# A change to a kernel

A Trainium2 kernel in raw Bass. Each change is traced through the code before it is run; then its result is given, and at the end why.

## The inputs

From the reference program:

~~~python
kernel_name = 'mk_gnn_ffn_d1_gnn_r32_f92a8b'
_drawn_inputs = setup_inputs
def setup_inputs(seed: int=0):
    np.random.seed(seed)
    _w = jnp.asarray
    def _rec_inputs():
        import jax
        import jax.numpy as jnp
        _gk = jax.random.key(seed)
        x = -0.0003019 + 1 * jax.random.normal(jax.random.fold_in(_gk, 1), (10000, 1024), jnp.float32)
        src = jax.random.randint(jax.random.fold_in(_gk, 2), (5000,), 0, 10000, jnp.int32)
        dst = jnp.minimum((10000 * jax.random.uniform(jax.random.fold_in(_gk, 3), (5000,)) ** 2.0).astype(jnp.int32), 9999)
        _o = jnp.argsort(dst, stable=True)
        src = src[_o]
        dst = dst[_o]
        return (x, src, dst)
    x, src, dst = _rec_inputs()
    def _L0_gnn_setup():
        import jax, jax.numpy as jnp
        import numpy as np
        N = 625
        E = 10000
        D_IN = 1024
        D_OUT = 1024
        key = jax.random.key(seed)
        k1, k2, k3, k4 = jax.random.split(key, 4)
        x = jax.random.normal(k1, (N, D_IN), dtype=jnp.float32)
        edge_index = jax.random.randint(k2, (2, E), 0, N, dtype=jnp.int64)
        W = jax.random.normal(k3, (D_OUT, D_IN), dtype=jnp.float32) * (1.0 / np.sqrt(D_IN))
        b = jax.random.normal(k4, (D_OUT,), dtype=jnp.float32) * 0.01
        return {'x': x, 'edge_index': edge_index, 'W': W, 'b': b}
    _L0_gnn_all = _L0_gnn_setup()
    _L0_gnn_in = {k: v for k, v in _L0_gnn_all.items() if k in ('W', 'b')}
    del _L0_gnn_all
    def _L0_ffn_setup():
        import jax, jax.numpy as jnp
        import numpy as np
        B, S, D = (8, 128, 1024)
        E, R, K = (6, 16, 2)
        key = jax.random.key(seed)
        ks = jax.random.split(key, 9)
        sc = 0.02
        return {'x': jax.random.normal(ks[0], (B, S, D), jnp.float32), 'base_W': jax.random.normal(ks[1], (D, D), jnp.float32) * sc, 'base_b': jax.random.normal(ks[2], (D,), jnp.float32) * sc, 'shared_A': jax.random.normal(ks[3], (R, D), jnp.float32) * sc, 'shared_B': jax.random.normal(ks[4], (D, R), jnp.float32) * sc, 'routed_A': jax.random.normal(ks[5], (E, R, D), jnp.float32) * sc, 'routed_B': jax.random.normal(ks[6], (E, D, R), jnp.float32) * sc, 'router_W': jax.random.normal(ks[7], (E, D), jnp.float32) * sc, 'router_b': jax.random.normal(ks[8], (E,), jnp.float32) * sc}
    _L0_ffn_all = _L0_ffn_setup()
    _L0_ffn_in = {k: v for k, v in _L0_ffn_all.items() if k in ('base_W', 'base_b', 'shared_A', 'shared_B', 'routed_A', 'routed_B', 'router_W', 'router_b')}
    del _L0_ffn_all
    return {'x': x, 'src': src, 'dst': dst, 'L0_gnn_W': _L0_gnn_in['W'], 'L0_gnn_b': _L0_gnn_in['b'], 'L0_ffn_base_W': _L0_ffn_in['base_W'], 'L0_ffn_base_b': _L0_ffn_in['base_b'], 'L0_ffn_shared_A': _L0_ffn_in['shared_A'], 'L0_ffn_shared_B': _L0_ffn_in['shared_B'], 'L0_ffn_routed_A': _L0_ffn_in['routed_A'], 'L0_ffn_routed_B': _L0_ffn_in['routed_B'], 'L0_ffn_router_W': _L0_ffn_in['router_W'], 'L0_ffn_router_b': _L0_ffn_in['router_b']}
def setup_inputs(seed=0):
    import zlib
    import numpy as np
    out = dict(_drawn_inputs(seed))
    spreads = {}
    factors = {'L0_gnn_b': 7.577,
     'L0_ffn_base_b': 4.218,
     'L0_ffn_router_W': 7.87,
     'L0_ffn_router_b': 200.0}
    for name, (base, spread) in spreads.items():
        noise = np.random.default_rng([zlib.crc32(name.encode()), seed]).standard_normal(out[name].shape)
        drawn = base * np.exp(spread * noise) if base else spread * noise
        out[name] = jnp.asarray(drawn.astype(out[name].dtype))
    for name, factor in factors.items():
        out[name] = (out[name] * factor).astype(out[name].dtype)
    return out
~~~

## The kernel

This version passes the check below. Parts that the changes do not touch are left out, as marked.

~~~python
from contextlib import ExitStack
import concourse.bass as bass
from concourse import mybir
F32 = mybir.dt.float32
F32R = mybir.dt.float32r
BF16 = mybir.dt.bfloat16
I32 = mybir.dt.int32
U32 = mybir.dt.uint32
ALU = mybir.AluOpType
ACT = mybir.ActivationFunctionType
AX = mybir.AxisListType
P = 128
N = 10000
D = 1024
E = 5000
TILES = -(-N // P)
NPAD = TILES * P
CHUNKS = -(-E // P)
EPAD = CHUNKS * P
KB = D // P
HALF = 512
EXPERTS, RANK, TOPK = 6, 16, 2
ROUTED = RANK
LOGITS = RANK * (EXPERTS + 1)
HCOLS = LOGITS + EXPERTS
BCOLS = HCOLS + D
CUTS = [0, 380, 760, BCOLS]
KLOW = LOGITS + 1
LN_EPS = 1e-5
GATE_EPS = 1e-6
SPILLW = D + 1
FAR = 20000
ROUNDS, SKIPPED = 4, 2
LANE_SLOTS = TILES * ROUNDS
SLOTS = P * LANE_SLOTS
DEEP = 6
COMPARED = 16
RANK_AT, SCATTER_AT, BASE_AT = 4, 58, 68
class Chain:
    def __init__(self, sem):
        self.sem, self.at = sem, 0
    def link(self, eng, ins):
        self.at += 1
        ins.then_inc(self.sem, 1)
        eng.wait_ge(self.sem, self.at)
class LoopChain:
    def __init__(self, sem, per):
        self.sem, self.per, self.tile, self.at = sem, per, 0, 0
    def start(self, tile):
        self.tile, self.at = tile, 0
    def link(self, eng, ins):
        self.at += 1
        ins.then_inc(self.sem, 1)
        eng.wait_ge(self.sem, self.tile * self.per + self.at)
    def end(self):
        assert self.at == self.per, (self.at, self.per)
class Step:
    def __init__(self, k, q):
        self.k, self.q, self.i = k, q, DEEP * k + q
    def has(self, a):
        return not isinstance(self.i, int) or 0 <= self.i + a < TILES
    def tile(self, a):
        return self.i + a
    def mod(self, a, n):
        return (self.q + a) % n
    def uses(self, a, n):
        return self.k * (DEEP // n) + (self.q + a) // n + 1
def pipeline(eng, body, first, last, ahead):
    a = DEEP
    b = (TILES - ahead) // DEEP * DEEP
    for i in range(first, a):
        body(Step(i // DEEP, i % DEEP))
    with eng.Fori(a // DEEP, b // DEEP) as k:
        for q in range(DEEP):
            body(Step(k, q))
    for i in range(b, last + 1):
        body(Step(i // DEEP, i % DEEP))
# ... lines 78 to 90 left out
PIECES = rank_pieces()
RANK_PARTS = 1 + max(place for step in PIECES for _, _, _, place in step)
def gnn_ffn(nc, x, src, dst, w_t, b, base_t, b_low, router_b, out, deg_dram, spill_dram):
    h_dram = nc.dram_tensor("h_rows", (NPAD + P, D), F32).ap()
    r_dram = nc.dram_tensor("r_rows", (NPAD + P, D), F32).ap()
    slot_dram = nc.dram_tensor("slots", (SLOTS + EPAD, 1), I32).ap()
    with ExitStack() as ctx:
        def sem(name):
            return ctx.enter_context(nc.semaphore(name))
        def bank(name):
            return ctx.enter_context(nc.psum_tensor(name, [P, HALF], F32))
        base = -(-nc.sbuf_base // 64) * 64
        at = [base]
        size = {F32: 4, F32R: 4, I32: 4, U32: 4, BF16: 2}
        def place(name, shape, dt, offset=None):
            n = size[dt]
            for s in shape[1:]:
                n *= s
            here = at[0] if offset is None else offset
            if offset is None:
                at[0] += -(-n // 32) * 32
            return nc.alloc_sbuf_tensor_at(name, shape, dt, offset=here), here
        def sb(name, shape, dt, offset=None):
            return place(name, shape, dt, offset)[0]
        ident = sb("ident", [P, P], F32)
        rb_rows = sb("rb_rows", [P, EXPERTS], F32)
        before = sb("before", [P, EXPERTS, EXPERTS], F32)
        dis = sb("dis", [P, TILES], F32)
        dis2 = sb("dis2", [P, TILES], F32)
        sqd = sb("sqd", [P, TILES], F32)
        neg_half = sb("neg_half", [P, TILES], F32)
        offs = sb("offs", [P, TILES, ROUNDS], I32)
        taken = sb("taken", [P, TILES, SKIPPED], F32)
        row_now = [sb(f"row_now{q}", [P, ROUNDS], U32) for q in range(2)]
        tick = sb("tick", [P, 1], F32)
        tick_pool = sb("tick_pool", [P, 12], F32)
        tick_act = sb("tick_act", [P, 1], F32)
        spill_flag = sb("spill_flag", [1, 1], I32)
        spill_row = sb("spill_row", [P, CHUNKS], U32)
# ... lines 130 to 165 left out
        iota = sb("iota", [P, P], F32)
# ... lines 167 to 200 left out
        rows_end = at[0]
        at[0] = w_at
        acc = [sb(f"acc{q}", [P, D], F32) for q in range(DEEP)]
        z = [sb(f"z{q}", [P, D], F32) for q in range(2)]
        z_hi = [sb(f"z_hi{q}", [P, KB, P], F32R) for q in range(2)]
        z_lo = [sb(f"z_lo{q}", [P, KB, P], F32R) for q in range(2)]
        g = [[sb(f"g{q}{r}", [P, D], F32) for r in range(SKIPPED + 1)] for q in range(2)]
        here = at[0]
        at[0] = w_at + DEEP * 4 * D
        xg = sb("xg", [P, D], F32)
        ug = sb("ug", [P, D], F32)
        spill_diag, spill_ones, same, spill_low = (sb(n, [P, P], F32) for n in (
            "spill_diag", "spill_ones", "same", "spill_low"))
# ... lines 214 to 219 left out
        ctx.enter_context(nc.sbuf_tensor("slab", [P, slab // 4 + 16], F32))
# ... lines 221 to 227 left out
        bl_in = sem("bl_in")
        x_in = [sem(f"x_in{q}") for q in range(5)]
        h_stored = [sem(f"h_stored{q}") for q in range(2)]
        r_stored, zero_stored = sem("r_stored"), sem("zero_stored")
        slots_set, slots_put, slots_in = sem("slots_set"), sem("slots_put"), sem("slots_in")
        r_in = [sem(f"r_in{q}") for q in range(DEEP)]
        g_in = [[sem(f"g_in{q}{r}") for r in range(SKIPPED + 1)] for q in range(2)]
        g_full = [sem(f"g_full{q}") for q in range(2)]
        out_stored = [sem(f"out_stored{q}") for q in range(DEEP)]
        consts, zeroed, ident_ok, half_ok = (sem("consts"), sem("zeroed"), sem("ident_ok"),
                                             sem("half_ok"))
        w_hi_ok, w_lo_ok, rest_hi_ok, rest_lo_ok = (sem("w_hi_ok"), sem("w_lo_ok"),
                                                    sem("rest_hi_ok"), sem("rest_lo_ok"))
        ends_ok, ends_done = sem("ends_ok"), sem("ends_done")
# ... lines 242 to 254 left out
        acc_chain, scale_chain = sem("acc_chain"), sem("scale_chain")
# ... lines 256 to 269 left out
        def rows(t):
            return bass.ds(t * P, P)
        def part(q, v):
            a = HCOLS if v == 0 else 0
            return (bo[q][v][:, a:CUTS[v + 1] - CUTS[v]],
                    slice(CUTS[v] + a - HCOLS, CUTS[v + 1] - HCOLS))
        block = ctx.enter_context(nc.Block())
        @block.sync
        def _(sp):
            def load_x(t):
                sp.dma_start(xn[t % 5][:], x[rows(t), :]).then_inc(x_in[t % 5], 16)
            def load_w(k):
                sp.dma_start(w_raw[:, k, :], w_t[k * P:(k + 1) * P, :]).then_inc(w_in[k], 16)
# ... lines 283 to 293 left out
            load_x(3)
            sp.dma_start(b_rows[:], b.partition_broadcast(P)).then_inc(rows_in, 16)
            load_x(4)
            sp.dma_start(rb_rows[:], router_b.partition_broadcast(P)).then_inc(rows_in, 16)
            sp.dma_start(src_row_i[:], src.partition_broadcast(P)).then_inc(edges_row_in, 16)
            sp.dma_start(bl_raw[:], b_low).then_inc(bl_in, 16)
            sp.wait_ge(consts, 9)
            sp.dma_start(h_dram[NPAD:NPAD + P, :], zeros[:]).then_inc(zero_stored, 16)
            sp.dma_start(r_dram[NPAD:NPAD + P, :], zeros[:]).then_inc(zero_stored, 16)
            sp.dma_start(slot_dram[0:SLOTS, :].rearrange("(p s) a -> p (s a)", p=P),
                         offs[:].rearrange("p t r -> p (t r)")).then_inc(slots_set, 16)
            def store_rows(t):
                sp.wait_ge(h_ok, t + 1)
                sp.dma_start(h_dram[rows(t), :], hrow[t % 2][:]).then_inc(h_stored[t % 2], 16)
                sp.wait_ge(r_ok, t + 1)
                sp.dma_start(r_dram[rows(t), :], xn[t % 5][:]).then_inc(r_stored, 16)
                if t + 5 < TILES:
                    sp.wait_ge(r_stored, 16 * (t + 1))
                    load_x(t + 5)
# ... lines 313 to 328 left out
            def step(s):
                if s.has(-1):
                    t = s.tile(-1)
                    a = s.mod(-1, DEEP)
                    sp.wait_ge(out_ok, 3 * (t + 1))
                    sp.dma_start(out[rows(t), :], acc[a][:]).then_inc(out_stored[a], 16)
                if s.has(5):
                    a = s.mod(5, DEEP)
                    if s.has(-1):
                        sp.wait_ge(out_stored[a], 16 * (s.uses(5, DEEP) - 1))
                    sp.dma_start(acc[a][:], r_dram[rows(s.tile(5)), :]).then_inc(r_in[a], 16)
            sp.wait_ge(rows_ready, 1)
            pipeline(sp, step, -5, TILES, 5)
            for q in range(DEEP):
                sp.wait_ge(out_stored[q], 16 * ((TILES - 1 - q) // DEEP + 1))
            sp.wait_ge(slots_set, 16)
            sp.wait_ge(slots_in, 16)
        @block.gpsimd
        def _(pool):
            def carry_wait(n):
                nc.gpsimd.tensor_tensor(tick_pool[:, n:n + 1], neg_half[:, 0:1],
                                        neg_half[:, 0:1], ALU.mult)
            nc.gpsimd.memset(neg_half[:], -0.5).then_inc(half_ok, 1)
            nc.gpsimd.memset(ident[:], 0.0).then_inc(zeroed, 1)
            pool.wait_ge(zeroed, 1)
            nc.gpsimd.affine_select(out=ident[:], in_=ident[:], compare_op=ALU.not_equal, fill=1.0,
                                    base=0, pattern=[[-1, P]], channel_multiplier=1) \
                .then_inc(ident_ok, 1)
            nc.gpsimd.iota(iota_i[:], pattern=[[1, P]], base=0, channel_multiplier=0) \
                .then_inc(consts, 1)
            nc.gpsimd.iota(lane_i[:], pattern=[[0, 1]], base=0, channel_multiplier=1) \
                .then_inc(consts, 1)
            nc.gpsimd.iota(dump_i[:], pattern=[[P, CHUNKS]], base=SLOTS, channel_multiplier=1) \
                .then_inc(consts, 1)
            nc.gpsimd.iota(offs[:, :, 0:SKIPPED], pattern=[[0, TILES], [0, SKIPPED]], base=FAR,
                           channel_multiplier=0).then_inc(consts, 1)
            nc.gpsimd.iota(offs[:, :, SKIPPED:ROUNDS],
                           pattern=[[0, TILES], [0, ROUNDS - SKIPPED]], base=NPAD,
                           channel_multiplier=1).then_inc(consts, 1)
            nc.gpsimd.memset(zeros[:], 0.0).then_inc(consts, 1)
            nc.gpsimd.memset(hs[:], 1.0).then_inc(consts, 1)
            nc.gpsimd.memset(before[:], 1.0).then_inc(consts, 1)
            nc.gpsimd.memset(rank_parts[:], 0.0).then_inc(consts, 1)
            def rstd(t):
                pool.wait_ge(stats_ok, t + 1)
                nc.gpsimd.tensor_tensor(pw[:], pin[:], neg_half[:, 0:1], ALU.pow) \
                    .then_inc(rstd_ok, 1)
            pool.wait_ge(half_ok, 1)
            rstd(0)
            nc.gpsimd.memset(earlier_of[:], 1.0).then_inc(consts, 1)
            pool.wait_ge(consts, 10)
            rstd(1)
            nc.gpsimd.affine_select(out=earlier_of[:, CHUNKS, :], in_=earlier_of[:, CHUNKS, :],
                                    compare_op=ALU.is_gt, fill=0.0, base=0, pattern=[[-1, P]],
                                    channel_multiplier=1).then_inc(consts, 1)
            nc.gpsimd.affine_select(out=before[:], in_=before[:], compare_op=ALU.is_gt, fill=0.0,
                                    base=0, pattern=[[1, EXPERTS], [-1, EXPERTS]],
                                    channel_multiplier=0).then_inc(consts, 1)
            for t in range(TILES):
                if t == 2:
                    pool.wait_ge(deg_ok, 1)
                    nc.gpsimd.tensor_tensor(dis[:, 0:4], deg[:, 0:4], neg_half[:, 0:4], ALU.pow) \
                        .then_inc(dis_ok, 1)
# ... lines 392 to 396 left out
                if SCATTER_AT <= t < SCATTER_AT + CHUNKS // 5:
                    if t == SCATTER_AT:
                        pool.wait_ge(slots_set, 16)
                        pool.wait_ge(slots_ok, 1)
                        carry_wait(0)
                    for c in range(5 * (t - SCATTER_AT), 5 * (t - SCATTER_AT) + 5):
                        nc.gpsimd.indirect_dma_start(
                            slot_dram, bass.IndirectOffsetOnAxis(ap=slot_u[:, c:c + 1], axis=0),
                            dst_i[:, c:c + 1], None, bounds_check=SLOTS + EPAD - 1,
                            oob_is_err=True).then_inc(slots_put, 16)
            for q in range(2):
                pool.wait_ge(h_stored[q], 16 * ((TILES - 1 - q) // 2 + 1))
            pool.wait_ge(r_stored, 16 * TILES)
            pool.wait_ge(zero_stored, 32)
            pool.wait_ge(slots_in, 16)
            pool.wait_ge(tables_ok, 1)
            spills = pool.value_load(spill_flag[0:1, 0:1], min_val=0, max_val=1)
            with pool.If(spills > 0):
                nc.gpsimd.memset(spill_low[:], 1.0).then_inc(spill_zeroed, 1)
                nc.gpsimd.memset(xg[:], 0.0).then_inc(spill_zeroed, 1)
                pool.wait_ge(spill_zeroed, 2)
                nc.gpsimd.affine_select(out=spill_low[:], in_=spill_low[:], compare_op=ALU.is_gt,
                                        fill=0.0, base=0, pattern=[[-1, P]],
                                        channel_multiplier=1).then_inc(spill_low_ok, 1)
                nc.gpsimd.memset(spill_ones[:], 1.0).then_inc(spill_low_ok, 1)
                with pool.Fori(0, CHUNKS) as c:
                    nc.gpsimd.tensor_copy(row_now[0][:, 0:1], spill_row[:, bass.ds(c, 1)]) \
                        .then_inc(spill_copied, 1)
                    pool.wait_ge(spill_copied, c + 1)
                    carry_wait(1)
                    nc.gpsimd.indirect_dma_start(
                        xg[:], None, h_dram,
                        bass.IndirectOffsetOnAxis(ap=row_now[0][:, 0:1], axis=0),
                        bounds_check=NPAD - 1, oob_is_err=False).then_inc(spill_in, 16)
                    pool.wait_ge(spill_sum_ok, 2 * (c + 1))
                    carry_wait(2)
                    nc.gpsimd.indirect_dma_start(
                        r_dram, bass.IndirectOffsetOnAxis(ap=target[:, 0:1], axis=0), ug[:],
                        None, bounds_check=NPAD + P - 1, oob_is_err=True, compute_op=ALU.add) \
                        .then_inc(spill_added, 16)
                    pool.wait_ge(spill_added, 16 * (c + 1))
            carry_wait(3)
            pool.sem_inc(rows_ready, 1)
            def step(s):
                if s.has(3):
                    q = s.mod(3, 2)
                    pool.wait_ge(g_in[q][SKIPPED], 16 * s.uses(3, 2))
                    carry_wait(4 + 4 * (s.q % 2))
                    nc.gpsimd.indirect_dma_start(
                        g[q][SKIPPED][:], None, h_dram,
                        bass.IndirectOffsetOnAxis(ap=row_now[q][:, ROUNDS - 1:ROUNDS], axis=0),
                        bounds_check=NPAD + P - 1, oob_is_err=True, compute_op=ALU.add) \
                        .then_inc(g_full[q], 16)
                if s.has(2):
                    pool.wait_ge(acc_stats_ok, s.tile(2) + 1)
                    nc.gpsimd.tensor_tensor(pw[:], pin[:], neg_half[:, 0:1], ALU.pow) \
                        .then_inc(acc_rstd_ok, 1)
                if s.has(4):
                    t = s.tile(4)
                    q = s.mod(4, 2)
                    nc.gpsimd.tensor_copy(row_now[q][:], offs[:, bass.ds(t, 1), :]) \
                        .then_inc(row_copied, 1)
                    pool.wait_ge(row_copied, t + 1)
                    carry_wait(5 + 4 * (s.q % 2))
                    for r in (SKIPPED, 0, 1):
                        skips = r < SKIPPED
                        nc.gpsimd.indirect_dma_start(
                            g[q][r][:], None, h_dram,
                            bass.IndirectOffsetOnAxis(ap=row_now[q][:, r:r + 1], axis=0),
                            bounds_check=(NPAD if skips else NPAD + P) - 1,
                            oob_is_err=not skips).then_inc(g_in[q][r], 16)
            pipeline(pool, step, -4, TILES - 3, 5)
        @block.scalar
        def _(act):
            def normalise(t):
                act.wait_ge(x_in[t % 5], 16 * (t // 5 + 1))
                act.wait_ge(scales_ok, t + 1)
                if t >= 2:
                    act.wait_ge(ut_done, 2 * (t - 1))
                nc.scalar.activation(un[t % 2][:], xn[t % 5][:], ACT.Identity, bias=shift[:],
                                     scale=scale[:]).then_inc(un_ok, 1)
            def high_parts(t):
                if t >= 2:
                    act.wait_ge(first_done, 2 * (t - 1))
                for h in range(2):
                    act.wait_ge(ut_done, 2 * t + h + 1)
                    nc.scalar.activation(u_hi[t % 2][:, 4 * h:4 * h + 4, :],
                                         bt[h][:].rearrange("p (k n) -> p k n", n=P),
                                         ACT.Copy).then_inc(u_hi_ok, 1)
# ... lines 486 to 498 left out
            def w_high(k):
                act.wait_ge(w_in[k], 16)
                nc.scalar.activation(w_hi[:, k, :], w_raw[:, k, :], ACT.Copy).then_inc(w_hi_ok, 1)
# ... lines 502 to 530 left out
            def step(s):
                if s.has(2):
                    n = s.tile(2)
                    act.wait_ge(acc_scales_ok, n + 1)
                    if s.has(0):
                        act.wait_ge(zt_done, 2 * (n - 1))
                    nc.scalar.activation(z[s.mod(2, 2)][:], acc[s.mod(2, DEEP)][:], ACT.Identity,
                                         bias=shift[:], scale=scale[:]).then_inc(z_ok, 1)
                if s.has(0):
                    act.wait_ge(logits_ok, s.tile(0) + 1)
                    nc.scalar.activation(ex[:], lg[:], ACT.Exp, accum_out=ex_sum[:]) \
                        .then_inc(exp_ok, 1)
                if s.has(1):
                    n = s.tile(1)
                    for h in range(2):
                        act.wait_ge(zt_done, 2 * n + h + 1)
                        if h == 0 and s.has(-1):
                            act.wait_ge(second_done, 3 * s.tile(0))
                        nc.scalar.activation(z_hi[s.mod(1, 2)][:, 4 * h:4 * h + 4, :],
                                             bt[h][:].rearrange("p (k n) -> p k n", n=P),
                                             ACT.Copy).then_inc(z_hi_ok, 1)
                if s.has(0):
                    act.wait_ge(hst_done, s.tile(0) + 1)
                    nc.scalar.activation(hs_hi[:], bt[0][0:KLOW, 0:P], ACT.Copy) \
                        .then_inc(hs_hi_ok, 1)
            pipeline(act, step, -2, TILES - 1, 5)
        @block.tensor
        def _(pe):
            def passes(ps, hi, lo, m_hi, m_lo, n, k, ends):
                nc.tensor.matmul(ps, hi[:, k, :], m_hi[:, k, n], start=(k == 0), stop=False)
                nc.tensor.matmul(ps, hi[:, k, :], m_lo[:, k, n], start=False, stop=False)
                return nc.tensor.matmul(ps, lo[:, k, :], m_hi[:, k, n], start=False,
                                        stop=(ends and k == KB - 1))
            def transposes(of, done):
                for h in range(2):
                    for k in range(4):
                        last = nc.tensor.transpose(bt[h][:, k * P:(k + 1) * P],
                                                   of[:, (4 * h + k) * P:(4 * h + k + 1) * P],
                                                   ident[:])
                    last.then_inc(done, 1)
            def transpose_rows(t):
                pe.wait_ge(un_ok, t + 1)
                if t >= 1:
                    pe.wait_ge(u_lo_ok, 2 * t)
                if t == 3:
                    pe.wait_ge(deg_ok, 1)
                transposes(un[t % 2], ut_done)
# ... lines 578 to 626 left out
            with pe.If(spills > 0):
                pe.wait_ge(spill_low_ok, 2)
                with pe.Fori(0, CHUNKS) as c:
                    pe.wait_ge(spill_diag_ok, c + 1)
                    nc.tensor.matmul(six[0][:, 0:P], spill_ones[:], spill_diag[:], start=True,
                                     stop=True).then_inc(spill_keys_done, 1)
                    pe.wait_ge(spill_in, 16 * (c + 1))
                    pe.wait_ge(spill_same_ok, c + 1)
# ... lines 635 to 638 left out
            def second(s, v, ks):
                c0, c1 = CUTS[v], CUTS[v + 1]
                q = s.mod(0, 2)
                for k in ks:
                    last = passes(bo[q][v][:, 0:c1 - c0], z_hi[q], z_lo[q], base_hi, base_lo,
                                  slice(c0, c1), k, True)
                return last
            def step(s):
                if s.has(0):
                    p = s.tile(0)
                    pe.wait_ge(z_hi_ok, 2 * (p + 1))
                    pe.wait_ge(z_lo_ok, 2 * (p + 1))
                    if not s.has(-1):
                        pe.wait_ge(rest_hi_ok, KB + 1)
                        pe.wait_ge(rest_lo_ok, KB + 1)
                    if s.has(-2):
                        pe.wait_ge(out_ok, 3 * s.tile(-1))
                    second(s, 0, range(KB)).then_inc(h_done, 1)
                if s.has(1):
                    pe.wait_ge(z_ok, s.tile(1) + 1)
                    if s.has(-1):
                        pe.wait_ge(hs_lo_ok, s.tile(0))
                    transposes(z[s.mod(1, 2)], zt_done)
                if s.has(0):
                    p = s.tile(0)
                    q = s.mod(0, 2)
                    second(s, 1, range(KB))
                    second(s, 2, range(KB // 2))
                    pe.wait_ge(hs_ok, p + 1)
                    if s.has(1):
                        pe.wait_ge(z_lo_ok, 2 * s.tile(1) + 1)
                    nc.tensor.transpose(bt[0][0:KLOW, 0:P], hs[:], ident[:]).then_inc(hst_done, 1)
                    second(s, 2, range(KB // 2, KB))
                    pe.wait_ge(hs_hi_ok, p + 1)
                    pe.wait_ge(hs_lo_ok, p + 1)
                    for v in range(3):
                        ps, cols = part(q, v)
                        nc.tensor.matmul(ps, hs_hi[:], bl_hi[:, cols], start=False, stop=False,
                                         skip_group_check=True)
                        nc.tensor.matmul(ps, hs_hi[:], bl_lo[:, cols], start=False, stop=False,
                                         skip_group_check=True)
                        nc.tensor.matmul(ps, hs_lo[:], bl_hi[:, cols], start=False, stop=True,
                                         skip_group_check=True).then_inc(second_done, 1)
            pipeline(pe, step, -1, TILES - 1, 5)
        @block.vector
        def _(dve):
            rows_c = Chain(row_chain)
            edge = Chain(edge_chain)
            def link(ins):
                edge.link(dve, ins)
            def statistics(t):
                xt = xn[t % 5]
                dve.wait_ge(x_in[t % 5], 16 * (t // 5 + 1))
                for h in range(2):
                    rows_c.link(dve, nc.vector.bn_stats(st[:, h, :], xt[:, h * HALF:(h + 1) * HALF]))
                nc.vector.memset(tick[:], 0.0)
                rows_c.link(dve, nc.vector.bn_aggr(mv[:], st[:].rearrange("p a b -> p (a b)")))
                nc.vector.tensor_scalar(pin[:], mv[:, 1:2], LN_EPS, None, ALU.add) \
                    .then_inc(stats_ok, 1)
            def scales(t):
                dve.wait_ge(rstd_ok, t + 1)
                if t >= 1:
                    dve.wait_ge(un_ok, t)
                rows_c.link(dve, nc.vector.tensor_copy(scale[:], pw[:]))
                nc.vector.scalar_tensor_tensor(shift[:], mv[:, 0:1], -1.0, scale[:], ALU.mult,
                                               ALU.mult).then_inc(scales_ok, 1)
            def low_rows(t):
                for h in range(2):
                    dve.wait_ge(u_hi_ok, 2 * t + h + 1)
                    nc.vector.tensor_tensor(u_lo[t % 2][:, 4 * h:4 * h + 4, :],
                                            bt[h][:].rearrange("p (k n) -> p k n", n=P),
                                            u_hi[t % 2][:, 4 * h:4 * h + 4, :].bitcast(F32),
                                            ALU.subtract).then_inc(u_lo_ok, 1)
            def w_low(k):
                dve.wait_ge(w_hi_ok, k + 1)
                nc.vector.tensor_tensor(w_lo[:, k, :], w_raw[:, k, :], w_hi[:, k, :].bitcast(F32),
                                        ALU.subtract).then_inc(w_lo_ok, 1)
            def finish_rows(t):
                if t == 0:
                    dve.wait_ge(rows_in, 32)
                    dve.wait_ge(dis_ok, 1)
                    link(nc.vector.tensor_tensor(sqd[:, 0:4], deg[:, 0:4], dis[:, 0:4], ALU.mult))
                if t == 4:
                    dve.wait_ge(dis_ok, 2)
                    link(nc.vector.tensor_tensor(sqd[:, 4:TILES], deg[:, 4:TILES],
                                                 dis[:, 4:TILES], ALU.mult))
                dve.wait_ge(h0_ok, 2 * (t + 1))
                nc.vector.scalar_tensor_tensor(hrow[t % 2][:], b_rows[:], dis[:, t:t + 1],
                                               hrow[t % 2][:], ALU.mult, ALU.add).then_inc(h_ok, 1)
                dve.wait_ge(h_ok, t + 1)
                nc.vector.scalar_tensor_tensor(xn[t % 5][:], xn[t % 5][:], sqd[:, t:t + 1],
                                               hrow[t % 2][:], ALU.mult, ALU.add).then_inc(r_ok, 1)
            def degrees():
                dve.wait_ge(ends_done, 1)
                nc.vector.tensor_copy(src_i[:], six[5][:, 0:CHUNKS])
                link(nc.vector.tensor_copy(dst_i[:], six[5][:, P:P + CHUNKS]))
                nc.vector.memset(tick[:], 0.0).then_inc(hot_ok, 1)
                dve.wait_ge(consts, 11)
                for v, (op, by) in enumerate([(ALU.logical_shift_right, 7),
                                              (ALU.bitwise_and, P - 1)]):
                    link(nc.vector.tensor_scalar(parts_i[:, v, :], src_i[:], by, None, op))
                link(nc.vector.tensor_copy(parts[:], parts_i[:]))
                link(nc.vector.tensor_copy(iota[:], iota_i[:]))
                nc.vector.tensor_tensor(
                    hot_tile[:], parts[:, 0, :].unsqueeze(2).to_broadcast([P, CHUNKS, TILES]),
# ... lines 744 to 749 left out
            def columns():
                dve.wait_ge(edges_row_in, 16)
                link(nc.vector.tensor_copy(src_row[:], src_row_i[:]))
                link(nc.vector.tensor_copy(srcs[:], src_i[:]))
                link(nc.vector.tensor_copy(dsts[:], dst_i[:]))
                link(nc.vector.tensor_copy(dump[:], dump_i[:]))
                link(nc.vector.tensor_copy(lane[:], lane_i[:]))
            def compare(pieces):
                every = src_row[:].rearrange("q (c p) -> q c p", p=P)
                for c, a, to, where in pieces:
                    first = CHUNKS - c + a
                    link(nc.vector.scalar_tensor_tensor(
                        same_src[:, 0:to - a, :], every[:, a:to, :], srcs[:, c:c + 1],
                        earlier_of[:, first:first + to - a, :], ALU.is_equal, ALU.mult,
                        accum_out=rank_parts[:, where, c:c + 1]))
            def slot_table():
# ... lines 766 to 777 left out
                link(nc.vector.tensor_tensor(slot[:], slot[:], real[:], ALU.mult))
                nc.vector.tensor_tensor(slot_u[:], slot[:], dump[:], ALU.add).then_inc(slots_ok, 1)
                nc.vector.tensor_reduce(over_max[:], over[:], AX.X, ALU.max).then_inc(max_ok, 1)
                link(nc.vector.tensor_scalar(srcs[:], srcs[:], lane[:], 1.0, ALU.add, ALU.add))
# ... lines 782 to 799 left out
            for t in range(TILES + 1):
# ... lines 801 to 816 left out
                if t + 2 < TILES:
                    scales(t + 2)
                if t == 2:
                    finish_rows(0)
                    finish_rows(1)
                if t == RANK_AT - 1:
                    dve.wait_ge(consts, 12)
                    columns()
                if RANK_AT <= t < RANK_AT + len(PIECES):
                    compare(PIECES[t - RANK_AT])
                if t == SCATTER_AT - 1:
                    slot_table()
                if t == SCATTER_AT:
                    dve.wait_ge(max_done, 1)
                    link(nc.vector.tensor_reduce(over_max[0:1, :], bt[0][0:1, 0:P], AX.X, ALU.max))
                    nc.vector.tensor_copy(spill_flag[:], over_max[0:1, :]).then_inc(tables_ok, 1)
                if t == BASE_AT:
                    dve.wait_ge(slots_in, 16)
                    link(nc.vector.tensor_scalar(taken[:], offs[:, :, 0:SKIPPED], float(NPAD), None,
                                                 ALU.is_lt))
                if t == BASE_AT - 4:
                    dve.wait_ge(rest_hi_ok, 1)
                    nc.vector.tensor_tensor(bl_lo[:], bl_raw[:], bl_hi[:].bitcast(F32),
                                            ALU.subtract).then_inc(rest_lo_ok, 1)
                if BASE_AT + 2 <= t < BASE_AT + 2 + KB:
# ... lines 842 to 847 left out
            with dve.If(spills > 0):
# ... lines 849 to 851 left out
                with dve.Fori(0, CHUNKS) as c:
# ... lines 853 to 876 left out
                    nc.vector.tensor_scalar(target[:], key_now[:], lane[:], float(NPAD), ALU.add,
                                            ALU.add).then_inc(spill_sum_ok, 1)
                    dve.wait_ge(spill_sum_done, c + 1)
                    for h in range(2):
                        ins = nc.vector.tensor_copy(ug[:, h * HALF:(h + 1) * HALF], bt[h][:])
                    pick.link(dve, ins)
                    pick.end()
                    nc.vector.memset(tick[:], 0.0).then_inc(spill_sum_ok, 1)
            accs = LoopChain(acc_chain, 6)
            scale_c = LoopChain(scale_chain, 1)
            route = LoopChain(route_chain, 12)
            def add_skipping(s):
                n = s.tile(3)
                q = s.mod(3, 2)
                a = acc[s.mod(3, DEEP)]
                accs.start(n)
                dve.wait_ge(r_in[s.mod(3, DEEP)], 16 * s.uses(3, DEEP))
                for r in range(SKIPPED):
                    dve.wait_ge(g_in[q][r], 16 * s.uses(3, 2))
                    accs.link(dve, nc.vector.scalar_tensor_tensor(
                        a[:], g[q][r][:], taken[:, bass.ds(n, 1), r], a[:], ALU.mult, ALU.add))
            def acc_statistics(s):
                n = s.tile(3)
                q = s.mod(3, 2)
                a = acc[s.mod(3, DEEP)]
                dve.wait_ge(g_full[q], 16 * s.uses(3, 2))
                accs.link(dve, nc.vector.tensor_tensor(a[:], a[:], g[q][SKIPPED][:], ALU.add))
                for h in range(2):
                    accs.link(dve, nc.vector.bn_stats(st[:, h, :], a[:, h * HALF:(h + 1) * HALF]))
                nc.vector.memset(tick[:], 0.0)
                accs.link(dve, nc.vector.bn_aggr(mv[:], st[:].rearrange("p a b -> p (a b)")))
                nc.vector.tensor_scalar(pin[:], mv[:, 1:2], dis2[:, bass.ds(n, 1)], LN_EPS,
                                        ALU.mult, ALU.add).then_inc(acc_stats_ok, 1)
                accs.end()
            def acc_scales(s):
                n = s.tile(2)
                scale_c.start(n)
                dve.wait_ge(acc_rstd_ok, n + 1)
                if s.has(1):
                    dve.wait_ge(z_ok, n)
                scale_c.link(dve, nc.vector.tensor_tensor(scale[:], pw[:], dis[:, bass.ds(n, 1)],
                                                          ALU.mult))
                nc.vector.scalar_tensor_tensor(shift[:], mv[:, 0:1], -1.0, scale[:], ALU.mult,
                                               ALU.mult).then_inc(acc_scales_ok, 1)
                scale_c.end()
            def finish(s):
                t = s.tile(-1)
                for v in range(3):
                    ps, cols = part(s.mod(-1, 2), v)
                    dve.wait_ge(second_done, 3 * t + v + 1)
                    av = acc[s.mod(-1, DEEP)][:, cols]
                    nc.vector.scalar_tensor_tensor(av, av, dis[:, bass.ds(t, 1)], ps, ALU.mult,
                                                   ALU.add).then_inc(out_ok, 1)
            def choose(s):
                p = s.tile(0)
                bh = bo[s.mod(0, 2)][0]
                route.start(p)
                dve.wait_ge(h_done, p + 1)
                route.link(dve, nc.vector.tensor_tensor(lg[:], bh[:, LOGITS:HCOLS], rb_rows[:],
                                                        ALU.add))
                route.link(dve, nc.vector.tensor_reduce(lg_max[:], lg[:], AX.X, ALU.max))
                nc.vector.tensor_scalar(lg[:], lg[:], lg_max[:], None, ALU.subtract) \
                    .then_inc(logits_ok, 1)
                dve.wait_ge(exp_ok, p + 1)
                route.link(dve, nc.vector.reciprocal(ex_sum[:], ex_sum[:]))
                route.link(dve, nc.vector.tensor_scalar(gate[:], ex[:], ex_sum[:], None, ALU.mult))
                sq = [P, EXPERTS, EXPERTS]
                other, own = (gate[:].unsqueeze(1).to_broadcast(sq),
                              gate[:].unsqueeze(2).to_broadcast(sq))
                route.link(dve, nc.vector.tensor_tensor(above[:], other, own, ALU.is_gt))
                route.link(dve, nc.vector.tensor_tensor(tied[:], other, own, ALU.is_equal))
                route.link(dve, nc.vector.tensor_tensor(tied[:], tied[:], before[:], ALU.mult))
                route.link(dve, nc.vector.tensor_tensor(above[:], above[:], tied[:], ALU.add))
                route.link(dve, nc.vector.tensor_reduce(place_of[:], above[:], AX.X, ALU.add))
                route.link(dve, nc.vector.scalar_tensor_tensor(
                    wt[:], place_of[:], float(TOPK), gate[:], ALU.is_lt, ALU.mult,
                    accum_out=wt_sum[:]))
                route.link(dve, nc.vector.tensor_scalar(wt_sum[:], wt_sum[:], GATE_EPS, None,
                                                        ALU.add))
                route.link(dve, nc.vector.reciprocal(wt_sum[:], wt_sum[:]))
                route.end()
                nc.vector.tensor_scalar(wt[:], wt[:], wt_sum[:], None, ALU.mult) \
                    .then_inc(route_last, 1)
                nc.vector.tensor_copy(hs[:, 0:ROUTED], bh[:, 0:ROUTED])
                dve.wait_ge(route_last, p + 1)
                nc.vector.tensor_tensor(
                    hs[:, ROUTED:LOGITS].rearrange("p (e r) -> p e r", r=RANK),
                    bh[:, ROUTED:LOGITS].rearrange("p (e r) -> p e r", r=RANK),
                    wt[:].unsqueeze(2).to_broadcast([P, EXPERTS, RANK]), ALU.mult) \
                    .then_inc(hs_ok, 1)
            def low_parts(s):
                for h in range(2):
                    dve.wait_ge(z_hi_ok, 2 * s.tile(1) + h + 1)
                    nc.vector.tensor_tensor(z_lo[s.mod(1, 2)][:, 4 * h:4 * h + 4, :],
                                            bt[h][:].rearrange("p (k n) -> p k n", n=P),
                                            z_hi[s.mod(1, 2)][:, 4 * h:4 * h + 4, :].bitcast(F32),
                                            ALU.subtract).then_inc(z_lo_ok, 1)
            def step(s):
                if s.has(-1):
                    finish(s)
                if s.has(2):
                    acc_scales(s)
                if s.has(3):
                    add_skipping(s)
                if s.has(0):
                    choose(s)
                if s.has(1):
                    low_parts(s)
                if s.has(3):
                    acc_statistics(s)
                if s.has(0):
                    p = s.tile(0)
                    dve.wait_ge(hs_hi_ok, p + 1)
                    nc.vector.tensor_tensor(hs_lo[:], bt[0][0:KLOW, 0:P], hs_hi[:].bitcast(F32),
                                            ALU.subtract).then_inc(hs_lo_ok, 1)
            pipeline(dve, step, -3, TILES, 5)
def kernel(x, src, dst, L0_gnn_W, L0_gnn_b, L0_ffn_base_W, L0_ffn_base_b, L0_ffn_shared_A,
# ... lines 994 to 997 left out
    def padded(a, n, fill):
        p = np.full((n,) + a.shape[1:], fill, a.dtype)
        p[:a.shape[0]] = a
        return p
# ... lines 1002 to 1017 left out
    aps = [nc.dram_tensor(n, v.shape, mybir.dt.from_np(v.dtype), kind="ExternalInput").ap()
           for n, v in arrays.items()]
    out = nc.dram_tensor("out", (NPAD, D), F32, kind="ExternalOutput").ap()
    deg = nc.dram_tensor("deg", (NPAD, 1), F32).ap()
    spill = nc.dram_tensor("spill", (NPAD + P, SPILLW), F32).ap()
# ... lines 1023 to 1026 left out
~~~

## The check

Each version is built for the chip and then run in the instruction-level simulator with its race detector on. The run must end, and the outputs must be finite and agree with the reference within bounds. A version can fail by a data race, a semaphore race, a deadlock, NaN or inf, wrong values, a read of memory that it has not written, or a refusal by the build. The simulator fills memory that was never written with NaN and refuses most reads of bytes that still belong to an earlier tile.

## Change 1, to the kernel above

~~~diff
--- before.py
+++ after.py
@@ -30,7 +30,7 @@
 GATE_EPS = 1e-6
 SPILLW = D + 1
 FAR = 20000
-ROUNDS, SKIPPED = 4, 2
+ROUNDS = 4
 LANE_SLOTS = TILES * ROUNDS
 SLOTS = P * LANE_SLOTS
 DEEP = 6
@@ -120,7 +120,7 @@
         sqd = sb("sqd", [P, TILES], F32)
         neg_half = sb("neg_half", [P, TILES], F32)
         offs = sb("offs", [P, TILES, ROUNDS], I32)
-        taken = sb("taken", [P, TILES, SKIPPED], F32)
+        taken = sb("taken", [P, TILES, ROUNDS], F32)
         row_now = [sb(f"row_now{q}", [P, ROUNDS], U32) for q in range(2)]
         tick = sb("tick", [P, 1], F32)
         tick_pool = sb("tick_pool", [P, 12], F32)
@@ -204,7 +204,7 @@
         z = [sb(f"z{q}", [P, D], F32) for q in range(2)]
         z_hi = [sb(f"z_hi{q}", [P, KB, P], F32R) for q in range(2)]
         z_lo = [sb(f"z_lo{q}", [P, KB, P], F32R) for q in range(2)]
-        g = [[sb(f"g{q}{r}", [P, D], F32) for r in range(SKIPPED + 1)] for q in range(2)]
+        g = [[sb(f"g{q}{r}", [P, D], F32) for r in range(ROUNDS)] for q in range(2)]
         here = at[0]
         at[0] = w_at + DEEP * 4 * D
         xg = sb("xg", [P, D], F32)
@@ -231,8 +231,7 @@
         r_stored, zero_stored = sem("r_stored"), sem("zero_stored")
         slots_set, slots_put, slots_in = sem("slots_set"), sem("slots_put"), sem("slots_in")
         r_in = [sem(f"r_in{q}") for q in range(DEEP)]
-        g_in = [[sem(f"g_in{q}{r}") for r in range(SKIPPED + 1)] for q in range(2)]
-        g_full = [sem(f"g_full{q}") for q in range(2)]
+        g_in = [[sem(f"g_in{q}{r}") for r in range(ROUNDS)] for q in range(2)]
         out_stored = [sem(f"out_stored{q}") for q in range(DEEP)]
         consts, zeroed, ident_ok, half_ok = (sem("consts"), sem("zeroed"), sem("ident_ok"),
                                              sem("half_ok"))
@@ -360,14 +359,11 @@
                 .then_inc(consts, 1)
             nc.gpsimd.iota(dump_i[:], pattern=[[P, CHUNKS]], base=SLOTS, channel_multiplier=1) \
                 .then_inc(consts, 1)
-            nc.gpsimd.iota(offs[:, :, 0:SKIPPED], pattern=[[0, TILES], [0, SKIPPED]], base=FAR,
+            nc.gpsimd.iota(offs[:], pattern=[[0, TILES], [0, ROUNDS]], base=FAR,
                            channel_multiplier=0).then_inc(consts, 1)
-            nc.gpsimd.iota(offs[:, :, SKIPPED:ROUNDS],
-                           pattern=[[0, TILES], [0, ROUNDS - SKIPPED]], base=NPAD,
-                           channel_multiplier=1).then_inc(consts, 1)
+            nc.gpsimd.memset(before[:], 1.0).then_inc(consts, 1)
             nc.gpsimd.memset(zeros[:], 0.0).then_inc(consts, 1)
             nc.gpsimd.memset(hs[:], 1.0).then_inc(consts, 1)
-            nc.gpsimd.memset(before[:], 1.0).then_inc(consts, 1)
             nc.gpsimd.memset(rank_parts[:], 0.0).then_inc(consts, 1)
             def rstd(t):
                 pool.wait_ge(stats_ok, t + 1)
@@ -438,15 +434,6 @@
             carry_wait(3)
             pool.sem_inc(rows_ready, 1)
             def step(s):
-                if s.has(3):
-                    q = s.mod(3, 2)
-                    pool.wait_ge(g_in[q][SKIPPED], 16 * s.uses(3, 2))
-                    carry_wait(4 + 4 * (s.q % 2))
-                    nc.gpsimd.indirect_dma_start(
-                        g[q][SKIPPED][:], None, h_dram,
-                        bass.IndirectOffsetOnAxis(ap=row_now[q][:, ROUNDS - 1:ROUNDS], axis=0),
-                        bounds_check=NPAD + P - 1, oob_is_err=True, compute_op=ALU.add) \
-                        .then_inc(g_full[q], 16)
                 if s.has(2):
                     pool.wait_ge(acc_stats_ok, s.tile(2) + 1)
                     nc.gpsimd.tensor_tensor(pw[:], pin[:], neg_half[:, 0:1], ALU.pow) \
@@ -458,13 +445,11 @@
                         .then_inc(row_copied, 1)
                     pool.wait_ge(row_copied, t + 1)
                     carry_wait(5 + 4 * (s.q % 2))
-                    for r in (SKIPPED, 0, 1):
-                        skips = r < SKIPPED
+                    for r in range(ROUNDS):
                         nc.gpsimd.indirect_dma_start(
                             g[q][r][:], None, h_dram,
                             bass.IndirectOffsetOnAxis(ap=row_now[q][:, r:r + 1], axis=0),
-                            bounds_check=(NPAD if skips else NPAD + P) - 1,
-                            oob_is_err=not skips).then_inc(g_in[q][r], 16)
+                            bounds_check=NPAD - 1, oob_is_err=False).then_inc(g_in[q][r], 16)
             pipeline(pool, step, -4, TILES - 3, 5)
         @block.scalar
         def _(act):
@@ -832,7 +817,7 @@
                     nc.vector.tensor_copy(spill_flag[:], over_max[0:1, :]).then_inc(tables_ok, 1)
                 if t == BASE_AT:
                     dve.wait_ge(slots_in, 16)
-                    link(nc.vector.tensor_scalar(taken[:], offs[:, :, 0:SKIPPED], float(NPAD), None,
+                    link(nc.vector.tensor_scalar(taken[:], offs[:], float(NPAD), None,
                                                  ALU.is_lt))
                 if t == BASE_AT - 4:
                     dve.wait_ge(rest_hi_ok, 1)
@@ -882,25 +867,25 @@
                     pick.link(dve, ins)
                     pick.end()
                     nc.vector.memset(tick[:], 0.0).then_inc(spill_sum_ok, 1)
-            accs = LoopChain(acc_chain, 6)
+            accs = LoopChain(acc_chain, 7)
             scale_c = LoopChain(scale_chain, 1)
             route = LoopChain(route_chain, 12)
-            def add_skipping(s):
+            def add_rows(s, rounds):
                 n = s.tile(3)
                 q = s.mod(3, 2)
                 a = acc[s.mod(3, DEEP)]
-                accs.start(n)
-                dve.wait_ge(r_in[s.mod(3, DEEP)], 16 * s.uses(3, DEEP))
-                for r in range(SKIPPED):
+                for r in rounds:
                     dve.wait_ge(g_in[q][r], 16 * s.uses(3, 2))
                     accs.link(dve, nc.vector.scalar_tensor_tensor(
                         a[:], g[q][r][:], taken[:, bass.ds(n, 1), r], a[:], ALU.mult, ALU.add))
+            def first_edges(s):
+                accs.start(s.tile(3))
+                dve.wait_ge(r_in[s.mod(3, DEEP)], 16 * s.uses(3, DEEP))
+                add_rows(s, range(2))
             def acc_statistics(s):
                 n = s.tile(3)
-                q = s.mod(3, 2)
                 a = acc[s.mod(3, DEEP)]
-                dve.wait_ge(g_full[q], 16 * s.uses(3, 2))
-                accs.link(dve, nc.vector.tensor_tensor(a[:], a[:], g[q][SKIPPED][:], ALU.add))
+                add_rows(s, range(2, ROUNDS))
                 for h in range(2):
                     accs.link(dve, nc.vector.bn_stats(st[:, h, :], a[:, h * HALF:(h + 1) * HALF]))
                 nc.vector.memset(tick[:], 0.0)
@@ -977,7 +962,7 @@
                 if s.has(2):
                     acc_scales(s)
                 if s.has(3):
-                    add_skipping(s)
+                    first_edges(s)
                 if s.has(0):
                     choose(s)
                 if s.has(1):
~~~

### Trace

1. The hunks, in order.
 - Constants: `SKIPPED` goes; `ROUNDS = 4` stays.
 - `taken` grows from [128, 79, 2] to [128, 79, 4] F32.
 - `g` grows from 3 to 4 buffers for each `q`, each 4096 bytes a partition.
 - `g_in` grows from 3 to 4 semaphores for each `q`; the two `g_full` go.
 - Pool constants: two iotas on `offs` become one; `memset(before)` moves ahead of `memset(zeros)`.
 - Pool `step`: the accumulating gather in `s.has(3)` goes, with its wait on `g_in[q][SKIPPED]` and its `carry_wait`.
 - Pool `step`: four plain gathers for each tile, all bounded by `NPAD - 1`, none an error when out of bounds.
 - Vector: `taken` is computed from all of `offs`.
 - Vector: `LoopChain(acc_chain, 7)`; `add_rows` runs for rounds 0 to 1 and then 2 to 3; `first_edges` replaces `add_skipping`.

2. Is a use of `SKIPPED` left behind? Every printed use is removed: `taken`, `g`, `g_in`, both iotas, both Pool gathers, the DVE comparison and both DVE adders. Parts of `slot_table` and other bodies are left out, so nothing can be said of them.

3. Space. `taken` grows by 79·2·4 = 632 bytes. In the overlay that starts at `w_at`, `acc` takes 24 KiB, `z` 8, `z_hi` 8, `z_lo` 8, and `g` goes from 24 to 32 KiB, so this side goes from 72 to 80 KiB. The other side of the overlay is in lines left out, and so is the sum in `slab`. The total cannot be formed. The spill buffers `xg`, `ug` and the four [128,128] tiles start at `w_at` + 24 KiB and take 4 + 4 + 2 KiB, so they end at 34 KiB, below `g` at 48 KiB.

4. Semaphore total: `g_in` gains 2 and `g_full` loses 2. The number is unchanged.

5. The Pool constants. Each increment of `consts` is counted, since one instruction has gone from the list. In the passing code:
 - 1 `iota_i`, 2 `lane_i`, 3 `dump_i`;
 - 4 `offs[:, :, 0:SKIPPED]`, 5 `offs[:, :, SKIPPED:ROUNDS]`;
 - 6 `zeros`, 7 `hs`, 8 `before`, 9 `rank_parts`;
 - 10 `earlier_of` memset;
 - 11 `affine_select` of `earlier_of`, 12 `affine_select` of `before`.
 The waits fit this exactly: `sp.wait_ge(consts, 9)`, `pool.wait_ge(consts, 10)` right after the `earlier_of` memset, `dve.wait_ge(consts, 11)` in `degrees`, and `dve.wait_ge(consts, 12)` at `t == RANK_AT - 1`.

6. The same count after the change:
 - 1 `iota_i`, 2 `lane_i`, 3 `dump_i`;
 - 4 `offs[:]`;
 - 5 `before`, 6 `zeros`, 7 `hs`, 8 `rank_parts`;
 - 9 `earlier_of` memset.
 The added `memset(before[:], 1.0)` might look like the replacement for the lost increment, but the old line `nc.gpsimd.memset(before[:], 1.0).then_inc(consts, 1)` three lines below is deleted in the same hunk. It is a move and adds nothing. The total is one lower, and no hunk lowers any wait.

7. What does the Pool queue do with this? It runs `pool.wait_ge(half_ok, 1)`, which the `neg_half` memset meets. Then `rstd(0)` waits `stats_ok >= 1`, which the Vector engine gives for row tile 0 without needing `consts` in the printed code. Then the `earlier_of` memset brings `consts` to 9. The next line is `pool.wait_ge(consts, 10)`. The only increments left are the two `affine_select` instructions, and both stand after this wait on the same queue, behind `rstd(1)`. The wait is on the queue that would have to issue them.

8. Could another engine supply the tenth increment? Every printed increment of `consts` is in the Pool block. If a left-out line on another engine added one, the passing code's wait at 10 could be met before `earlier_of` was written, and 12 would not be the full count; the exact match of 9, 10, 11 and 12 to the printed list speaks against one. The Pool lines left out inside the tile loop come after the stuck wait and cannot help.

9. What follows from the stall. `rstd(1)` is never issued, so `rstd_ok` stays at 1. `scales(1)` on the Vector engine waits `rstd_ok >= 2` for ever. `scales_ok` does not reach 2, so `normalise(1)` on the Scalar engine stops, `un_ok` stays at 1, and `transpose_rows(1)` on TensorE cannot run. `degrees`, if reached at all, would stop at `consts` 11. The sync queue passes its wait: `consts` does reach 9, now through `earlier_of`. Its reads of `zeros` and `offs` are then covered, since both were counted earlier, at 6 and 4. It stops later on `h_ok` or `r_ok`.

10. Is there a fault met before that stall? Up to it, the changed instructions are the one iota and the moved memset. `iota(offs[:], pattern=[[0, TILES], [0, ROUNDS]])` writes all [79, 4] elements with 20000 from SBUF-only GpSimd, the same form as the iota it replaces. `before` is rewritten only by its `affine_select` behind the wait. Neither touches bytes another engine has in use at that point.

11. The remaining places, briefly. The accumulator chain has 4 adds, 2 `bn_stats` and 1 `bn_aggr`, which is 7 and matches `LoopChain(acc_chain, 7)`. Empty slots hold 20000, above `NPAD - 1` = 10111, so the gather skips them and `taken` is 0 there. A skipped row keeps old bytes in `g`, and zero times NaN would be NaN. Whether all 32 KiB of `g` lie on bytes the first phase wrote depends on the left-out allocation. At tile `t`, `g[q]` is rewritten two tiles after its last use; Pool issues it after `acc_stats_ok` for `s.tile(2) + 1`, that is, for the tile that last used the same `q`, and each of the four reads is linked before `pin` is written. That reuse is ordered. Dropping the `g_full` wait leaves no read of `g` without a `g_in` wait in `add_rows`.

12. Weighing. The stall at `pool.wait_ge(consts, 10)` with nine increments available does not depend on data or timing, and comes during the first row tiles, long before any gather. The open question about stale `g` bytes lies behind it and would not be reached. A refusal over space or a leftover name is possible only through unseen lines. The forecast is a hang on the Pool queue.

Verdict before the run: it deadlocks (chance of passing: 2 in 100).

### Result

The version deadlocked.

~~~text
DeadlockException: Deadlock detected!
simulate(): machine quiescent with 11 timeline(s) still parked — deadlock:
  Core 0: PL waits for an instruction of its own.
  The program has branches, so an instruction said to be still to come may never run.
  Core 0: PL is stuck at I-889 (EventSemaphore, just before kernel.py:370): consts (Sem152) is 9 and must be >= 10. PL I-891 (TensorScalarAffineSelect, kernel.py:377) would add 1, but comes 2 instructions after this wait, on the same engine; 1 more instruction would add to it.
  Core 0: DVE is stuck at I-10096 (EventSemaphore, just before kernel.py:687): rstd_ok (Sem173) is 1 and must be >= 2. PL I-890 (TensorTensor, kernel.py:370) would add 1, but comes 1 instruction after I-889, where PL is stuck; 77 more instructions would add to it.
  Core 0: ACT is stuck at I-1635 (Activation, kernel.py:461): scales_ok (Sem174) is 1 and must be >= 2. DVE I-10099 (TensorScalarPtr, kernel.py:688) would add 1, but comes 2 instructions after I-10096, where DVE is stuck; 77 more
~~~

## Trying a fix

Steps 5 to 8 found this fault: PL I-889 is `pool.wait_ge(consts, 10)`, with `consts` at 9, and I-891, which would add 1, follows it on the same queue. DVE's `rstd_ok` at 1 and ACT's `scales_ok` at 1 are step 9's consequences. All four waits need renumbering.

~~~diff
--- before.py
+++ after.py
@@ -297,5 +297,5 @@
             sp.dma_start(src_row_i[:], src.partition_broadcast(P)).then_inc(edges_row_in, 16)
             sp.dma_start(bl_raw[:], b_low).then_inc(bl_in, 16)
-            sp.wait_ge(consts, 9)
+            sp.wait_ge(consts, 8)
             sp.dma_start(h_dram[NPAD:NPAD + P, :], zeros[:]).then_inc(zero_stored, 16)
             sp.dma_start(r_dram[NPAD:NPAD + P, :], zeros[:]).then_inc(zero_stored, 16)
@@ -373,5 +373,5 @@
             rstd(0)
             nc.gpsimd.memset(earlier_of[:], 1.0).then_inc(consts, 1)
-            pool.wait_ge(consts, 10)
+            pool.wait_ge(consts, 9)
             rstd(1)
             nc.gpsimd.affine_select(out=earlier_of[:, CHUNKS, :], in_=earlier_of[:, CHUNKS, :],
@@ -719,5 +719,5 @@
                 link(nc.vector.tensor_copy(dst_i[:], six[5][:, P:P + CHUNKS]))
                 nc.vector.memset(tick[:], 0.0).then_inc(hot_ok, 1)
-                dve.wait_ge(consts, 11)
+                dve.wait_ge(consts, 10)
                 for v, (op, by) in enumerate([(ALU.logical_shift_right, 7),
                                               (ALU.bitwise_and, P - 1)]):
@@ -806,5 +806,5 @@
                     finish_rows(1)
                 if t == RANK_AT - 1:
-                    dve.wait_ge(consts, 12)
+                    dve.wait_ge(consts, 11)
                     columns()
                 if RANK_AT <= t < RANK_AT + len(PIECES):
~~~

The waits become 8, 9, 10 and 11: the memsets through `rank_parts`, then `earlier_of`, then its `affine_select`, then that of `before`. The failing version already built, so space and names held. Two risks remain: a left-out wait on `consts`, and NaN in the larger `g`, where skipped rows keep old bytes that are multiplied by a zero in `taken`. The second now comes within reach; neither seems likely, so a pass is expected. Chance of passing: 83 in 100.

The patched version passed the check.

The run confirms that no left-out wait on `consts` blocks the patched version, and that reused `g` rows brought no NaN in this run; it was not run on a chip. The patch cures the fault and gives up nothing of the change. "All four waits need renumbering" is too strong: with 11 increments in all, the waits at 9 and 11 would still be met, one increment late. Those two hunks were not tested alone.

## Why change 1 failed

The deciding rule is in the code and the message: an in-order queue cannot pass a wait that only its own later instructions meet. Before the change, ten increments stood ahead of `pool.wait_ge(consts, 10)` and two behind it, so the wait could be met. After it, nine stood ahead and two behind.

A chip would hang as well: the Trainium skill's page on debugging hangs names an unsatisfiable semaphore wait as a usual cause.

The trace in hindsight. The forecast of the trace was right. Steps 5 to 7 decided it, by numbering each `consts` increment before and after. Step 9's chain through `rstd_ok` and `scales_ok` holds for the Vector and Scalar engines.

Step 8 inferred from the printed counts that no other engine adds to `consts`; the value at the stall agrees. The end of step 9, on where the sync queue stops, was a guess.

The patched version keeps the rest of the change. Its pass settles the doubts on space (step 3) and leftover names (step 2), and shows that stale `g` rows (step 11) gave no NaN in the simulator on these inputs. The text shown of the message does not name the sync or TensorE stops.

To carry over. When an edit merges, adds or removes an instruction that increments a counted semaphore, renumber all increments in issue order and compare every wait on it, on every engine. A moved line adds nothing to the count.
